# Output-bias addition in the GNN layer kernel moved from a GpSimd elementwise add to an accumulating DMA on the GpSimd queue, with its semaphore counts and waits

A Trainium2 kernel in raw Bass, reviewed for correctness before it was run.

## The reference

~~~python
import numpy as np
import jax
import jax.numpy as jnp
def _softmax(x, axis=-1):
    return jax.nn.softmax(x, axis=axis)
def _gelu(x):
    return jax.nn.gelu(x, approximate=True)
def _silu(x):
    return jax.nn.silu(x)
def _sigmoid(x):
    return jax.nn.sigmoid(x)
def _layernorm(x, axis=-1, eps=1e-05):
    m = jnp.mean(x, axis=axis, keepdims=True)
    v = jnp.var(x, axis=axis, keepdims=True)
    return (x - m) / jnp.sqrt(v + eps)
def _scatter_add(tgt, idx, src, axis=0):
    return tgt.at[idx].add(src)
def _segment_sum(src, seg, n):
    return jax.ops.segment_sum(src, seg, n)
kernel_name = 'mk_adj_preln_d1_adj_r2_1bf779'
def setup_inputs(seed: int=0):
    np.random.seed(seed)
    _w = jnp.asarray
    def _rec_inputs():
        import jax
        import jax.numpy as jnp
        _gk = jax.random.key(seed)
        x = 0.0002141 + 1 * jax.random.normal(jax.random.fold_in(_gk, 1), (128, 64, 384), jnp.float32)
        _a = jax.random.bernoulli(jax.random.fold_in(_gk, 2), 0.125, (128, 64, 64))
        _a = jnp.logical_or(_a, jnp.swapaxes(_a, -1, -2))
        _a = jnp.logical_or(_a, jnp.eye(64, dtype=bool))
        adj = _a.astype(jnp.int32)
        return (x, adj)
    x, adj = _rec_inputs()
    def _L0_gnn_setup():
        import jax, jax.numpy as jnp
        import numpy as np
        B, S, HID, DEP, DS, NTYPES = (8, 128, 384, 64, 384, 45)
        NEG = -1000000000.0
        key = jax.random.key(seed)
        ks = jax.random.split(key, 10)
        sc = lambda fan_in: 1.0 / np.sqrt(fan_in)
        return {'h': jax.random.normal(ks[0], (B, S, HID), dtype=jnp.float32), 'dep_type_matrix': jax.random.randint(ks[1], (B, S, S), 0, NTYPES), 'dep_emb_table': jax.random.normal(ks[2], (NTYPES, DEP), dtype=jnp.float32), 'W1_w': jax.random.normal(ks[3], (HID + DEP, DS), dtype=jnp.float32) * sc(HID + DEP), 'W1_b': jnp.zeros((DS,), dtype=jnp.float32), 'W2_w': jax.random.normal(ks[4], (HID + DEP, DS), dtype=jnp.float32) * sc(HID + DEP), 'W2_b': jnp.zeros((DS,), dtype=jnp.float32), 'gcn_w': jax.random.normal(ks[5], (HID, HID), dtype=jnp.float32) * sc(HID), 'gcn_b': jnp.zeros((HID,), dtype=jnp.float32), 'Wo_w': jax.random.normal(ks[6], (DS, HID), dtype=jnp.float32) * sc(DS), 'Wo_b': jnp.zeros((HID,), dtype=jnp.float32)}
    _L0_gnn_all = _L0_gnn_setup()
    _L0_gnn_in = {k: v for k, v in _L0_gnn_all.items() if k in ('dep_emb_table', 'W1_w', 'W1_b', 'W2_w', 'W2_b', 'gcn_w', 'gcn_b', 'Wo_w', 'Wo_b')}
    del _L0_gnn_all
    return {'x': x, 'adj': adj, 'L0_gnn_dep_emb_table': _L0_gnn_in['dep_emb_table'], 'L0_gnn_W1_w': _L0_gnn_in['W1_w'], 'L0_gnn_W1_b': _L0_gnn_in['W1_b'], 'L0_gnn_W2_w': _L0_gnn_in['W2_w'], 'L0_gnn_W2_b': _L0_gnn_in['W2_b'], 'L0_gnn_gcn_w': _L0_gnn_in['gcn_w'], 'L0_gnn_gcn_b': _L0_gnn_in['gcn_b'], 'L0_gnn_Wo_w': _L0_gnn_in['Wo_w'], 'L0_gnn_Wo_b': _L0_gnn_in['Wo_b']}
def reference(x, adj, L0_gnn_dep_emb_table, L0_gnn_W1_w, L0_gnn_W1_b, L0_gnn_W2_w, L0_gnn_W2_b, L0_gnn_gcn_w, L0_gnn_gcn_b, L0_gnn_Wo_w, L0_gnn_Wo_b):
    import jax
    import jax.numpy as jnp
    def _L0_gnn_ref(h, dep_type_matrix, dep_emb_table, W1_w, W1_b, W2_w, W2_b, gcn_w, gcn_b, Wo_w, Wo_b):
        import jax, jax.numpy as jnp
        import numpy as np
        B, S, HID, DEP, DS, NTYPES = (8, 128, 384, 64, 384, 45)
        NEG = -1000000000.0
        adj = dep_type_matrix != 0
        dep_emb = dep_emb_table[dep_type_matrix]
        hi_t = jnp.einsum('bid,de->bie', h, W1_w[:HID])[:, :, None, :] + jnp.einsum('bijd,de->bije', dep_emb, W1_w[HID:]) + W1_b
        hj_t = jnp.einsum('bjd,de->bje', h, W2_w[:HID])[:, None, :, :] + jnp.einsum('bijd,de->bije', dep_emb, W2_w[HID:]) + W2_b
        relevance = jnp.sum(hi_t * hj_t, axis=-1)
        masked = jnp.where(adj, relevance, NEG)
        A = jax.nn.softmax(masked, axis=2)
        h_syn = h
        for _ in range(1):
            aggregated = jnp.einsum('bij,bjd->bid', A, h_syn)
            h_syn = jax.nn.relu(aggregated @ gcn_w + gcn_b)
        return h_syn @ Wo_w + Wo_b
    h = jnp.maximum(_layernorm(x, axis=-1), 0.0)
    x = x + _L0_gnn_ref(h, adj, L0_gnn_dep_emb_table, L0_gnn_W1_w, L0_gnn_W1_b, L0_gnn_W2_w, L0_gnn_W2_b, L0_gnn_gcn_w, L0_gnn_gcn_b, L0_gnn_Wo_w, L0_gnn_Wo_b)
    return x
_drawn_inputs = setup_inputs
def setup_inputs(seed=0):
    import zlib
    import numpy as np
    out = dict(_drawn_inputs(seed))
    spreads = {'L0_gnn_W1_b': (0.0, 0.1),
     'L0_gnn_W2_b': (0.0, 0.1),
     'L0_gnn_gcn_b': (0.0, 0.1),
     'L0_gnn_Wo_b': (0.0, 0.1)}
    factors = {}
    for name, (base, spread) in spreads.items():
        noise = np.random.default_rng([zlib.crc32(name.encode()), seed]).standard_normal(out[name].shape)
        drawn = base * np.exp(spread * noise) if base else spread * noise
        out[name] = jnp.asarray(drawn.astype(out[name].dtype))
    for name, factor in factors.items():
        out[name] = (out[name] * factor).astype(out[name].dtype)
    return out
~~~

## The kernel before

This version passed the check below.

Parts that the change does not touch are left out, as marked.

~~~python
import concourse.bass as bass
from concourse import mybir
from contextlib import ExitStack
def gnn_layer_program(nc, x, adj, emb, W1, b1, W2, b2, gcn_w, gcn_b, Wo, bo, out):
    f32, f16, i32 = mybir.dt.float32, mybir.dt.float16, mybir.dt.int32
    ALU, ACT, AX = mybir.AluOpType, mybir.ActivationFunctionType, mybir.AxisListType
    ABSMAX, MAX = bass.bass_isa.ReduceOp.absmax, bass.bass_isa.ReduceOp.max
    P = 128
    GRAPHS, S, D = x.shape
    NT, DE = emb.shape
    DC = D // P
    KT = 4
    GT = P // S
    N = KT * P
    HALF = GRAPHS // GT // 2
    NSUP = GRAPHS * S // N
    EDGE = 1
    EPS = 1e-5
    HIDDEN = 2.0 ** 100
    H_SCALE = 2.0 ** 10
    W_TOP = 2.0 ** 13
    PROJ = 2.0 ** -18
    A_SCALE = 2.0 ** 14
    Z_DOWN = 2.0 ** -14
    Y_SCALE = H_SCALE * PROJ
    S_SCALE = Y_SCALE * H_SCALE
    TINY = 2.0 ** -40
    EXP_MASK = 0x7F800000
    EXP_FLIP = 254 << 23
    COEF_STEPS = 20
    TYPED = range(EDGE + 1, NT)
# ... lines 32 to 35 left out
    with ctx:
        def sb(name, shape, dt=f32):
            return ctx.enter_context(nc.sbuf_tensor(name, shape, dt))
        def sem(name):
            return ctx.enter_context(nc.semaphore(name))
# ... lines 41 to 44 left out
        gcn_raw = sb("gcn_raw", [P, DC, D + 1])
        bo_all = sb("bo_all", [P, 1, D])
        ident = sb("ident", [P, P])
        ident16 = sb("ident16", [P, P], f16)
# ... lines 49 to 53 left out
        QUARTERS = 4
# ... lines 55 to 75 left out
        wo_lo = sb("wo_lo", [P, DC, D], f16)
        x_all = sb("x_all", [P, NSUP, KT, D])
        adj_all = sb("adj_all", [P, NSUP * KT, S], i32)[:, :, :]
        bias_all = adj_all.bitcast(f32)
        w1_raw, w2_raw, w1T, w2T = (x_all[:, NSUP - 4 + n, 0:DC, :] for n in range(4))
        m_raw = x_all[:, NSUP - 5, 0:DC, :]
        product, q_row = (x_all[:, NSUP - 4 + n, DC, :] for n in (0, 1))
        w1_dep, w2_dep = (x_all[0:DE + 1, NSUP - 4 + n, DC, :] for n in (2, 3))
        wo_raw = x_all[:, NSUP - 10, 0:DC, :]
        stats6 = sb("stats6", [P, KT, 6])
        var_d = sb("var_d", [P, KT])[:, :]
# ... lines 87 to 119 left out
        excess = z32[:, :, :].rearrange("p c n -> p (c n)")[:, 0:2 * HALF // QUARTERS * S]\
                 .rearrange("p (t j) -> p t j", j=S)
        ty_x, ty_h, ty_hT_flat, ty_misc = (x_all[:, NSUP - 8 + n, :, :].rearrange("p k d -> p (k d)")
                                           for n in range(4))
        ty_x = ty_x.rearrange("p (k d) -> p k d", k=KT)
# ... lines 125 to 135 left out
        ty_pqT = sb("ty_pqT", [P, DC, NT])
        ty_vec = x_all[:, NSUP - 9, 0, 0:2 * DC * NT].rearrange("p (v c n) -> p v c n", v=2, c=DC)
        ty_pq = sb("ty_pq", [P, NT])
        ty_value = sb("ty_value", [P, NT])
        ty_row = x_all[:, NSUP - 9, 1, 0:KT * NT].rearrange("p (k n) -> p k n", k=KT)
        ty_stats6 = sb("ty_stats6", [P, KT, 6])
        ty_ln_mul = sb("ty_ln_mul", [P, KT])[:, :]
        ty_ln_add = sb("ty_ln_add", [P, KT])[:, :]
        bank = [ctx.enter_context(nc.psum_tensor(f"bank{i}", [P, 512], f32)) for i in range(8)]
        G_BANK, Z_BANK, HG_BANK, O_BANK = (0, 1, 2), (3, 4, 5), (0, 1, 2, 0), (3, 4, 5, 2)
        LAST_Z_BANK = (0, 1, 6)
        score_bank = bank[6][:, :].rearrange("p (k g j) -> p k g j", k=KT, g=GT)
        attT_bank = bank[7][:, :].bitcast(f16)[:, 0:N].rearrange("p (k g i) -> p k g i", k=KT, g=GT)
        names = """score_copied summed masked hg_moved attT_copied last_z_split attT_cleared ident16_made weighted
# ... lines 150 to 153 left out
            m_scale_ready m_high m_split gw_high gw_split gw_vector wo_high wo_split first_rows_done
            top_types top_types_all types_known consts_made bias_made stats_ready coef_ready h_ready h_split
            hT_landed g_done g_copied g_high g_split hg_done hg_high hg_split dot_done s_done scored
            maxed exp_bias_ready exp_done inverted att_ready attT_done attT_high z_done z_copied z_high
            z_split o_done o_added x_biased stored ty_emb_loaded ty_pe_setup ty_dve_setup ty_free ty_loaded
            ty_stats_ready ty_coef_ready ty_h_ready ty_t_done ty_hT_ready ty_rows_done ty_rows_ready
            ty_staged ty_column_done ty_dve_step ty_equal_done ty_term_done ty_added ty_base_made row_ready""".split()
        sems = {n: sem(n) for n in names}
        (score_copied, summed, masked, hg_moved, attT_copied, last_z_split, attT_cleared, ident16_made, weighted,
# ... lines 163 to 166 left out
         m_scale_ready, m_high, m_split, gw_high, gw_split, gw_vector, wo_high, wo_split, first_rows_done,
         top_types, top_types_all, types_known, consts_made, bias_made, stats_ready, coef_ready, h_ready, h_split,
         hT_landed, g_done, g_copied, g_high, g_split, hg_done, hg_high, hg_split, dot_done, s_done,
         scored, maxed, exp_bias_ready, exp_done, inverted, att_ready, attT_done, attT_high, z_done, z_copied,
         z_high, z_split, o_done, o_added, x_biased, stored, ty_emb_loaded, ty_pe_setup, ty_dve_setup, ty_free,
         ty_loaded, ty_stats_ready, ty_coef_ready, ty_h_ready, ty_t_done, ty_hT_ready, ty_rows_done,
         ty_rows_ready, ty_staged, ty_column_done, ty_dve_step, ty_equal_done, ty_term_done, ty_added,
         ty_base_made, row_ready) = [sems[n] for n in names]
        block = ctx.enter_context(nc.Block())
        LAST = NSUP - 1
        SC_M, SC_WO, SC_GCN = 0, 1, 2
        MOVES = 16 * 2 * GT
# ... lines 179 to 182 left out
        def _(sp):
            def load_x(s):
                sp.dma_start(x_all[:, s, :, :], x_rows[s, :, :, :]).then_inc(x_loaded, 16)
            def store_out(s):
                sp.wait_ge(o_added, KT * (s + 1))
                sp.dma_start(out_rows[s, :, :, :], x_all[:, s, :, :]).then_inc(stored, 16)
            def transpose_h(s, half):
                sp.wait_ge(h_split, s + 1)
# ... lines 191 to 194 left out
            def move_hg(s):
                sp.wait_ge(hg_split, KT * (s + 1))
                if not isinstance(s, int) or s >= 1:
                    sp.wait_ge(z_done, DC * s)
                for g in range(GT):
# ... lines 200 to 233 left out
            for k in range(KT):
                sp.wait_ge(o_added, KT * LAST + k + 1)
                sp.dma_start(out_rows[LAST, :, k, :], x_all[:, LAST, k, :]).then_inc(stored, 16)
            sp.wait_ge(stored, 16 * (LAST + KT))
        @block.gpsimd
        def _(pool):
            nc.gpsimd.memset(e_col[:, :], 1.0).then_inc(e_one, 1)
            nc.gpsimd.memset(ident[:, :], 0.0).then_inc(ident_zeroed, 1)
            nc.gpsimd.memset(ones[:, :], 1.0).then_inc(ones_made, 1)
            pool.wait_ge(ident_zeroed, 1)
            nc.gpsimd.affine_select(out=ident[:, :], in_=ident[:, :], compare_op=ALU.not_equal, fill=1.0,
                                    base=0, pattern=[[-1, P]], channel_multiplier=1).then_inc(ident_made, 1)
            nc.gpsimd.memset(attT_hi[:, :, :, :], 0.0).then_inc(attT_cleared, 1)
            def coefficients(s, stats, mul, add, counted):
                mean_e, mean_o, m2_e, m2_o = (stats[:, :, n] for n in (1, 4, 2, 5))
                done = 0
                def step(dst, in0, in1, op):
                    nonlocal done
                    if done:
                        pool.wait_ge(counted, COEF_STEPS * s + done)
                    nc.gpsimd.tensor_tensor(dst, in0, in1, op).then_inc(counted, 1)
                    done += 1
                step(root_sq, mean_e, mean_o, ALU.subtract)
                step(root_sq, root_sq, root_sq, ALU.mult)
                step(root_sq, root_sq, const["spread"], ALU.mult)
                step(var_d, m2_e, m2_o, ALU.add)
                step(var_d, var_d, root_sq, ALU.add)
                step(var_d, var_d, const["d_eps"], ALU.add)
                step(root, var_d, const["minus_half"], ALU.pow)
                step(var_d, var_d, const["minus_half"], ALU.mult)
                for _ in range(2):
                    step(root_sq, root, root, ALU.mult)
                    step(root_sq, root_sq, var_d, ALU.mult)
                    step(root_sq, root_sq, const["three_halves"], ALU.add)
                    step(root, root, root_sq, ALU.mult)
                step(mul, root, const["h_scale"], ALU.mult)
                step(root_sq, mean_e, mean_o, ALU.add)
                step(root_sq, root_sq, mul, ALU.mult)
                step(add, root_sq, const["minus_half"], ALU.mult)
                assert done == COEF_STEPS
            def main_coefficients(s):
                pool.wait_ge(stats_ready, s + 1)
                if not isinstance(s, int) or s >= 1:
                    pool.wait_ge(h_ready, 2 * KT * s)
                coefficients(s, stats6, ln_mul, ln_add, coef_ready)
            pool.dma_start(bo_all[:, 0, :], bo.partition_broadcast(P)).then_inc(bo_loaded, 16)
            def g_low_parts(s):
                for c in range(DC):
                    pool.wait_ge(g_high, DC * s + c + 1)
                    nc.gpsimd.tensor_tensor(g_parts[:, c, :, 1, :], g_graphs[:, c, :, :], g_parts[:, c, :, 0, :],
                                            ALU.subtract).then_inc(g_split, 1)
            for n, value in enumerate(const_values.values()):
                nc.gpsimd.memset(const_all[:, n, :], value)
            ins = nc.gpsimd.memset(minus_edge[:, :], -float(EDGE))
            ins.then_inc(consts_made, 1)
            pool.wait_ge(consts_made, 1)
            pool.wait_ge(ident_made, 1)
            nc.gpsimd.tensor_copy(ident16[:, :], ident[:, :]).then_inc(ident16_made, 1)
            main_coefficients(0)
            pool.wait_ge(weight_peaks, 1)
            nc.gpsimd.partition_all_reduce(peak_all[:, DC + 2:DC + 3], peak_part[:, DC + 2:DC + 3], P,
                                           ABSMAX).then_inc(weight_peaks_all, 1)
            pool.wait_ge(m_peaks, DC + 1)
            nc.gpsimd.partition_all_reduce(peak_all[:, 0:DC + 1], peak_part[:, 0:DC + 1], P,
                                           ABSMAX).then_inc(m_peaks_all, 1)
            main_coefficients(1)
            pool.wait_ge(top_types, QUARTERS)
            nc.gpsimd.partition_all_reduce(top_all[:, :], top_type[:, :], P, MAX).then_inc(top_types_all, 1)
            nc.gpsimd.tensor_scalar(bias_all[:, :, :], adj_all[:, :, :], -float(EDGE), HIDDEN,
                                    ALU.add, ALU.mult).then_inc(bias_made, 1)
            with typed(pool):
                with pool.Fori(0, NSUP) as s:
                    pool.wait_ge(ty_stats_ready, s + 1)
                    coefficients(s, ty_stats6, ty_ln_mul, ty_ln_add, ty_coef_ready)
                pool.wait_ge(ty_free, NSUP + 1)
            pool.wait_ge(wo_peak, 1)
            nc.gpsimd.partition_all_reduce(peak_all[:, DC + 1:DC + 2], peak_part[:, DC + 1:DC + 2], P,
                                           ABSMAX).then_inc(wo_peak_all, 1)
            pool.wait_ge(bo_loaded, 16)
            def iteration(s, prev=True, cur=True, nxt2=True):
                if cur and prev:
                    g_low_parts(s)
                if prev:
                    for c in (range(DC) if cur else (1,)):
                        pool.wait_ge(z_high, DC * (s - 1) + c + 1)
                        nc.gpsimd.tensor_tensor(z_lo[:, c, :], z32[:, c, :], z_hi[:, c, :],
                                                ALU.subtract).then_inc(z_split, 1)
                if nxt2:
                    main_coefficients(s + 2)
                if cur:
                    pool.wait_ge(h_ready, 2 * KT * (s + 1))
                    nc.gpsimd.tensor_tensor(x_all[:, s, :, :], x_all[:, s, :, :],
                                            bo_all[:, :, :].broadcast_to([P, KT, D]),
                                            ALU.add).then_inc(x_biased, 1)
            iteration(0, prev=False)
            iteration(1)
            with pool.Fori(2, LAST - 1) as s:
                iteration(s)
            iteration(LAST - 1, nxt2=False)
            iteration(LAST, nxt2=False)
            iteration(LAST + 1, cur=False, nxt2=False)
        @block.scalar
        def _(act):
            act.dma_start(w2_raw, W2[0:D, :].rearrange("(c p) e -> p c e", p=P)).then_inc(w2_loaded, 16)
            act.wait_ge(e_one, 1)
            act.dma_start(e_col[0:DE, :], emb[EDGE, :].rearrange("(k o) -> k o", o=1)).then_inc(e_loaded, 16)
            act.dma_start(w1_dep[0:DE, :], W1[D:D + DE, :]).then_inc(dep_loaded, 16)
            act.dma_start(w1_dep[DE:DE + 1, :], b1.rearrange("(o e) -> o e", o=1)).then_inc(dep_loaded, 16)
            act.dma_start(w2_dep[0:DE, :], W2[D:D + DE, :]).then_inc(dep_loaded, 16)
            act.dma_start(w2_dep[DE:DE + 1, :], b2.rearrange("(o e) -> o e", o=1)).then_inc(dep_loaded, 16)
            act.wait_ge(ones_made, 1)
            nc.scalar.activation(warm[:, :], ones[:, 0:1], ACT.Exp)
            def normalise(s):
                act.wait_ge(coef_ready, COEF_STEPS * (s + 1))
                if not isinstance(s, int) or s >= 1:
                    act.wait_ge(h_split, s)
                    act.wait_ge(hT_landed, 16 * s)
                for k in range(KT):
                    for to in (h_tok[:, k, :], h_parts[:, k, 0, :]):
                        nc.scalar.activation(to, x_all[:, s, k, :], ACT.Relu, bias=ln_add[:, k:k + 1],
                                             scale=ln_mul[:, k:k + 1]).then_inc(h_ready, 1)
            def g_chunk_out(s, c):
                act.wait_ge(g_done, DC * s + c + 1)
                nc.scalar.activation(g32[:, c, :], bank[G_BANK[c]][:, :], ACT.Identity,
                                     bias=pair_bias[:, c:c + 1], scale=PROJ).then_inc(g_copied, 1)
            def hg_high_part(s, k):
                act.wait_ge(hg_done, KT * s + k + 1)
                nc.scalar.activation(hg_hi[:, k, :], bank[HG_BANK[k]][:, 0:D], ACT.Copy,
                                     scale=PROJ).then_inc(hg_high, 1)
            def types_excess(n):
                if n == 0:
                    act.wait_ge(consts_made, 1)
                    act.wait_ge(adj_loaded, 16)
                if n == QUARTERS // 2:
                    act.wait_ge(adj_rest_loaded, 16)
                size = 2 * HALF // QUARTERS
                if n:
                    act.wait_ge(top_types, n)
                nc.scalar.activation(excess, adj_all[:, n * size:(n + 1) * size, :], ACT.Relu,
                                     bias=minus_edge[:, 0:1], accum_out=top_type[:, n:n + 1]).then_inc(top_types, 1)
            for c in range(DC):
                act.wait_ge(w_transposed, c + 1)
                nc.scalar.activation(w1T[:, c, :], bank[c][:, 0:D], ACT.Copy).then_inc(w_copied, 1)
            for c in range(DC):
                if c == DC - 1:
                    normalise(0)
                act.wait_ge(m_done, c + 1)
                nc.scalar.activation(m_raw[:, c, :], bank[c][:, 0:D], ACT.Copy).then_inc(m_copied, 1)
            act.wait_ge(weight_scales_ready, 1)
            for c in range(DC):
                nc.scalar.activation(gw_hi[:, c, 0:D], gcn_raw[:, c, 0:D], ACT.Copy,
                                     scale=scale[:, SC_GCN:SC_GCN + 1]).then_inc(gw_high, 1)
            types_excess(0)
            types_excess(1)
            hg_high_part(0, 0)
            act.wait_ge(m_scale_ready, 1)
            for c in range(DC):
                nc.scalar.activation(m_hi[:, c, :], m_raw[:, c, :], ACT.Copy,
                                     scale=scale[:, SC_M:SC_M + 1]).then_inc(m_high, 1)
            nc.scalar.activation(gw_hi[:, :, D], pair_vec[:, 1, :], ACT.Copy,
                                 scale=scale[:, SC_M:SC_M + 1]).then_inc(gw_high, 1)
            for k in range(1, KT):
                hg_high_part(0, k)
            types_excess(2)
            g_chunk_out(0, 0)
            types_excess(3)
            g_chunk_out(0, 1)
            g_chunk_out(0, 2)
            normalise(1)
            with typed(act):
# ... lines 404 to 409 left out
                act.wait_ge(ty_free, NSUP + 1)
            def iteration(s, prev=True, prev2=True, cur=True, nxt=True, nxt2=True):
                z_bank = Z_BANK if cur else LAST_Z_BANK
                for c in range(DC):
# ... lines 414 to 416 left out
                    if c == (1 if prev2 else DC - 1) and prev:
# ... lines 418 to 420 left out
                        nc.scalar.activation(attT_parts[:, :, :, :], attT_bank[:, :, :, :],
                                             ACT.Copy).then_inc(attT_copied, 1)
                if prev and not prev2:
                    act.wait_ge(wo_scale_ready, 1)
                    nc.scalar.activation(wo_hi[:, :, :], wo_raw[:, :, :], ACT.Copy,
# ... lines 426 to 451 left out
                if cur:
                    act.wait_ge(exp_bias_ready, s + 1)
                    for k in range(KT):
                        nc.scalar.activation(scores[:, k, :], scores[:, k, :], ACT.Exp,
                                             bias=exp_bias[:, k:k + 1], scale=exp_scale[:, 0:1],
                                             accum_out=row_sum[:, k:k + 1]).then_inc(exp_done, 1)
                if nxt2 and prev:
                    normalise(s + 2)
            iteration(0, prev=False, prev2=False)
            iteration(1, prev2=False)
            with act.Fori(2, LAST - 1) as s:
                iteration(s)
            iteration(LAST - 1, nxt2=False)
            iteration(LAST, nxt=False, nxt2=False)
            iteration(LAST + 1, cur=False, nxt=False, nxt2=False)
        @block.vector
        def _(dve):
            def statistics(s):
                dve.wait_ge(x_loaded, 16 * (s + 1))
                if not isinstance(s, int) or s >= 1:
                    dve.wait_ge(coef_ready, COEF_STEPS * s)
                for k in range(KT):
                    ins = nc.vector.bn_stats(stats6[:, k, :], x_all[:, s, k, :])
                ins.then_inc(stats_ready, 1)
            def token_low(s):
                dve.wait_ge(h_ready, 2 * KT * (s + 1))
                nc.vector.tensor_tensor(h_parts[:, :, 1, :], h_tok[:, :, :], h_parts[:, :, 0, :],
                                        ALU.subtract).then_inc(h_split, 1)
# ... lines 480 to 482 left out
            def scales(lo, hi, base):
# ... lines 484 to 487 left out
                nc.vector.tensor_scalar(flip_bits[:, lo:hi], peak_bits[:, lo:hi], -1.0, float(EXP_FLIP),
                                        ALU.mult, ALU.add).then_inc(scale_step, 1)
                nc.vector.tensor_scalar(unscale[:, lo:hi], peak_bits[:, lo:hi].bitcast(f32), 1.0 / W_TOP, None,
                                        ALU.mult).then_inc(scale_step, 1)
# ... lines 492 to 498 left out
            def hg_low_part(s, k):
                dve.wait_ge(hg_high, KT * s + k + 1)
                if not isinstance(s, int) or s >= 1:
                    dve.wait_ge(hg_moved, MOVES * s)
                nc.vector.scalar_tensor_tensor(hg_lo[:, k, :], bank[HG_BANK[k]][:, 0:D], PROJ,
# ... lines 504 to 508 left out
            dve.wait_ge(e_loaded, 16)
            nc.vector.tensor_copy(e_wide[:, :], e_col[:, :].broadcast_to([DE + 1, P])).then_inc(e_widened, 1)
            dve.wait_ge(gcn_loaded, 16)
            dve.wait_ge(gcn_b_loaded, 16)
            magnitude(DC + 2, gcn_raw[:, :, :], AX.XY, weight_peaks)
            def dot(out_col, rows, vector):
                if dots_made[0]:
                    dve.wait_ge(dot_done, dots_made[0])
                nc.vector.tensor_tensor_reduce(out=product[:, :], in0=rows, in1=vector, scale=1.0, scalar=0.0,
                                               op0=ALU.mult, op1=ALU.add, accum_out=out_col).then_inc(dot_done, 1)
                dots_made[0] += 1
            dots_made = [0]
# ... lines 521 to 587 left out
            with typed(dve):
# ... lines 589 to 596 left out
                      .then_inc(ty_dve_step, 1)
                dve.wait_ge(ty_dve_step, 3)
                nc.vector.tensor_tensor(ty_pqT[:, :, :], ty_pT[:, :, :], ty_qT[:, :, :],
                                        ALU.mult).then_inc(ty_dve_setup, 1)
                dve.wait_ge(ty_pe_setup, 3)
                for n in range(2):
                    for c in range(DC):
                        at = (n * DC + c) * NT
                        nc.vector.tensor_scalar(ty_vec[:, n, c, :], bank[6][:, at:at + NT],
                                                pair_vec[:, n, c:c + 1], scale[:, SC_M:SC_M + 1],
                                                ALU.subtract, ALU.mult).then_inc(ty_dve_step, 1)
                nc.vector.tensor_scalar(ty_pq[:, :], bank[7][:, 0:NT], pq_all[:, 0:1], scale[:, SC_M:SC_M + 1],
                                        ALU.subtract, ALU.mult).then_inc(ty_dve_step, 1)
                for t in range(NT):
                    ins = nc.vector.memset(ty_value[:, t:t + 1], float(t))
                ins.then_inc(ty_dve_step, 1)
                dve.wait_ge(ty_dve_step, 2 * DC + 5)
                nc.vector.tensor_scalar(ty_vec[:, :, :, :], ty_vec[:, :, :, :], Y_SCALE, None,
                                        ALU.mult).then_inc(ty_dve_step, 1)
                nc.vector.tensor_scalar(ty_pq[:, :], ty_pq[:, :], S_SCALE, None, ALU.mult).then_inc(ty_dve_step, 1)
                dve.wait_ge(ty_dve_step, 2 * DC + 7)
                dve.wait_ge(bias_made, 1)
                nc.vector.sem_inc(ty_free, 1)
                with dve.Fori(0, NSUP) as s:
                    dve.wait_ge(ty_loaded, 32 * (s + 1))
                    here = bias_all[:, bass.ds(KT * s, KT), :]
                    nc.vector.tensor_scalar(here, ty_types, 1.0, -1.0, ALU.min, ALU.add).then_inc(ty_base_made, 1)
                    dve.wait_ge(ty_base_made, 2 * s + 1)
                    nc.vector.tensor_scalar(here, here, HIDDEN, None, ALU.mult).then_inc(ty_base_made, 1)
                    for k in range(KT):
                        ins = nc.vector.bn_stats(ty_stats6[:, k, :], ty_x[:, k, :])
                    ins.then_inc(ty_stats_ready, 1)
                    dve.wait_ge(ty_t_done, s + 1)
                    for c in range(DC):
                        ins = nc.vector.tensor_copy(ty_hT[:, c, :], bank[4 + c][:, :])
                    ins.then_inc(ty_hT_ready, 1)
                    dve.wait_ge(ty_rows_done, s + 1)
                    nc.vector.tensor_tensor(ty_row[:, :, :],
                                            bank[7][:, 0:KT * NT].rearrange("p (k t) -> p k t", k=KT),
                                            ty_pq[:, :].unsqueeze(1).broadcast_to([P, KT, NT]),
                                            ALU.add).then_inc(ty_rows_ready, 1)
                    with dve.Fori(TYPED.start, TYPED.stop) as t:
                        n = len(TYPED) * s + t - TYPED.start
                        nc.vector.tensor_copy(ty_stage, ty_vec[:, 0, :, bass.ds(t, 1)].broadcast_to([P, DC, P]))\
                          .then_inc(ty_staged, 1)
                        nc.vector.tensor_scalar(ty_equal, ty_types, ty_value[:, bass.ds(t, 1)], None,
                                                ALU.is_equal).then_inc(ty_equal_done, 1)
                        dve.wait_ge(ty_rows_ready, s + 1)
                        dve.wait_ge(ty_base_made, 2 * s + 2)
                        dve.wait_ge(ty_column_done, n + 1)
                        dve.wait_ge(ty_equal_done, n + 1)
                        for g in range(GT):
                            rows = slice(g * S, (g + 1) * S)
                            for k in range(KT):
                                at = k * P + g * S
                                nc.vector.scalar_tensor_tensor(
                                    ty_term[rows, k, :], bank[4][rows, at:at + S], ty_row[rows, k, bass.ds(t, 1)],
                                    ty_equal[rows, k, :], ALU.add, ALU.mult).then_inc(ty_term_done, 1)
                        dve.wait_ge(ty_term_done, GT * KT * (n + 1))
                        nc.vector.tensor_tensor(here, ty_term, here, ALU.add).then_inc(ty_added, 1)
                        dve.wait_ge(ty_added, n + 1)
                    nc.vector.sem_inc(ty_free, 1)
            def attention_high(s, prev2=True):
                dve.wait_ge(attT_copied, s)
                if prev2:
                    dve.wait_ge(z_done, DC * (s - 1))
                else:
                    dve.wait_ge(attT_cleared, 1)
                for g in range(GT):
                    nc.vector.tensor_copy(attT_hi[g * S:(g + 1) * S, :, g, :],
                                          attT_parts[0:S, :, g, :]).then_inc(attT_high, 1)
            def z_high_part(s, c):
                dve.wait_ge(z_copied, DC * s + c + 1)
                nc.vector.tensor_copy(z_hi[:, c, :], z32[:, c, :]).then_inc(z_high, 1)
            def add_output(s, tiles):
                dve.wait_ge(x_biased, s + 1)
                for k in tiles:
                    dve.wait_ge(o_done, KT * s + k + 1)
                    nc.vector.scalar_tensor_tensor(x_all[:, s, k, :], bank[O_BANK[k]][:, 0:D],
                                                   out_scale[:, 0:1], x_all[:, s, k, :],
                                                   ALU.mult, ALU.add).then_inc(o_added, 1)
            def iteration(s, prev=True, prev2=True, cur=True, nxt=True, nxt2=True):
                if nxt and prev2:
                    token_low(s + 1)
                for c in range(DC):
                    if cur and prev:
                        if c == 0:
                            dve.wait_ge(s_done, s)
                        g_high_part(s, c)
                    if c == (1 if prev2 else DC - 1) and prev:
                        attention_high(s, prev2)
                if prev and not prev2:
                    dve.wait_ge(wo_high, 1)
                    low_part(wo_lo[:, :, :], wo_raw[:, :, :], wo_hi[:, :, :], SC_WO).then_inc(wo_split, 1)
                if prev:
                    for c in range(DC):
                        if prev2 and c == 0:
                            dve.wait_ge(o_done, KT * (s - 1))
                        z_high_part(s - 1, c)
                if nxt2 and not prev:
                    statistics(s + 2)
                if cur:
                    if prev:
                        for k in range(KT):
                            dve.wait_ge(hg_high, KT * s + k + 1)
                            nc.vector.tensor_scalar(row_term[:, k:k + 1], bank[HG_BANK[k]][:, D:D + 1], Y_SCALE,
                                                    pq_scaled[:, 0:1], ALU.mult, ALU.add).then_inc(row_ready, 1)
                            hg_low_part(s, k)
                            if k == 0 and nxt2 and prev2:
                                statistics(s + 2)
                    else:
                        dve.wait_ge(first_rows_done, 1)
                        dve.wait_ge(scale_step, 12)
                        nc.vector.tensor_scalar(row_term[:, :], bank[7][:, 0:KT], Y_SCALE, pq_scaled[:, 0:1],
                                                ALU.mult, ALU.add).then_inc(row_ready, KT)
                    if prev and not prev2:
                        token_low(s + 1)
                        statistics(s + 2)
                    if not prev:
                        token_low(1)
                    if not prev:
                        dve.wait_ge(bias_made, 1)
                    dve.wait_ge(row_ready, KT * (s + 1))
                    for k in range(KT):
                        nc.vector.tensor_scalar(masks[:, k, :], bias_all[:, KT * s + k, :], row_term[:, k:k + 1],
                                                None, ALU.add).then_inc(masked, 1)
                    dve.wait_ge(score_copied, 2 * GT * (s + 1))
                    nc.vector.tensor_tensor(scores[:, :, :], score_parts[:, 0, :, :], score_parts[:, 1, :, :],
                                            ALU.add).then_inc(summed, 1)
                    dve.wait_ge(summed, s + 1)
                    dve.wait_ge(masked, KT * (s + 1))
                    nc.vector.tensor_tensor(scores[:, :, :], scores[:, :, :], masks[:, :, :],
                                            ALU.add).then_inc(scored, 1)
                    dve.wait_ge(scored, s + 1)
                    nc.vector.tensor_reduce(row_max[:, :], scores[:, :, :], AX.X, ALU.max).then_inc(maxed, 1)
                    dve.wait_ge(maxed, s + 1)
                    nc.vector.tensor_scalar(exp_bias[:, :], row_max[:, :], exp_nscale[:, 0:1], None,
                                            ALU.mult).then_inc(exp_bias_ready, 1)
                early = 1 if nxt else 2
                if prev:
                    add_output(s - 1, range(early))
                if not prev:
                    dve.wait_ge(wo_peak_all, 1)
                    nc.vector.tensor_scalar(peak[:, SC_WO:SC_WO + 1], peak_all[:, DC + 1:DC + 2], TINY, None,
                                            ALU.max).then_inc(scale_step, 1)
                    scales(SC_WO, SC_WO + 1, 13)
                    nc.vector.tensor_scalar(out_half[:, :], unscale[:, SC_GCN:SC_GCN + 1], 1.0 / Y_SCALE, None,
                                            ALU.mult).then_inc(wo_scale_ready, 1)
                    dve.wait_ge(wo_scale_ready, 1)
                    nc.vector.tensor_scalar(out_scale[:, :], out_half[:, :], unscale[:, SC_WO:SC_WO + 1], None,
                                            ALU.mult).then_inc(scale_step, 1)
                if cur:
# ... lines 749 to 751 left out
                    nc.vector.tensor_tensor(att[:, :, :], scores[:, :, :],
                                            row_inv[:, :].unsqueeze(2).broadcast_to([P, KT, S]),
                                            ALU.mult).then_inc(weighted, 1)
                    dve.wait_ge(weighted, s + 1)
# ... lines 756 to 780 left out
            with dve.Fori(2, LAST - 1) as s:
                iteration(s)
            iteration(LAST - 1, nxt2=False)
            iteration(LAST, nxt=False, nxt2=False)
            last_aggregation()
            add_output(LAST, range(KT))
        @block.tensor
        def _(pe):
# ... lines 789 to 902 left out
            def iteration(s, half, prev2=True, cur=True):
# ... lines 904 to 921 left out
                def aggregation():
# ... lines 923 to 927 left out
                    for c in range(DC):
                        if prev2 and cur:
                            pe.wait_ge(o_added, KT * (s - 2) + c + 1)
                        if not cur and c == 2:
                            pe.wait_ge(score_copied, 2 * GT * NSUP)
                        for k in range(KT):
# ... lines 934 to 940 left out
                        last.then_inc(z_done, 1)
                if not cur:
                    transposed_attention()
                    aggregation()
# ... lines 945 to 953 left out
                hg_tile(0)
                if not prev2:
                    transposed_attention()
                    hg_tile(1)
# ... lines 958 to 962 left out
                scores_of(s, half)
                if not prev2:
                    pe.wait_ge(wo_split, 1)
                pe.wait_ge(z_split, DC * s)
# ... lines 967 to 998 left out
_INS = ['x', 'adj', 'L0_gnn_dep_emb_table', 'L0_gnn_W1_w', 'L0_gnn_W1_b', 'L0_gnn_W2_w', 'L0_gnn_W2_b',
        'L0_gnn_gcn_w', 'L0_gnn_gcn_b', 'L0_gnn_Wo_w', 'L0_gnn_Wo_b']
def kernel(**inputs):
# ... lines 1002 to 1007 left out
    for name in _INS:
        a = _np.ascontiguousarray(inputs[name])
        arrays[f"in_{name}_dram"] = a
        args.append(nc.dram_tensor(f"in_{name}_dram", a.shape, _mybir.dt.from_np(a.dtype), kind="ExternalInput").ap())
    shape = inputs['x'].shape
    args.append(nc.dram_tensor("out_0_dram", shape, _mybir.dt.float32, kind="ExternalOutput").ap())
# ... lines 1014 to 1017 left out
~~~

## The change

The output bias `bo` has to be added to each resident x supertile before the vector engine adds the projected result. The change takes this 1536-element-per-partition add off the GpSimd cores and gives it to a DMA that accumulates the broadcast `bo_all` into `x_all[:, s, :, :]`. Completion is counted in sixteens on `x_biased`. The explicit `h_ready` wait stays only where `main_coefficients(s + 2)` does not already imply it.

~~~diff
--- before.py
+++ after.py
@@ -320,12 +320,12 @@
                                                 ALU.subtract).then_inc(z_split, 1)
                 if nxt2:
                     main_coefficients(s + 2)
                 if cur:
-                    pool.wait_ge(h_ready, 2 * KT * (s + 1))
-                    nc.gpsimd.tensor_tensor(x_all[:, s, :, :], x_all[:, s, :, :],
-                                            bo_all[:, :, :].broadcast_to([P, KT, D]),
-                                            ALU.add).then_inc(x_biased, 1)
+                    if not nxt2:
+                        pool.wait_ge(h_ready, 2 * KT * (s + 1))
+                    pool.dma_start(x_all[:, s, :, :], bo_all[:, :, :].broadcast_to([P, KT, D]),
+                                   accum_op=ALU.add).then_inc(x_biased, 16)
             iteration(0, prev=False)
             iteration(1)
             with pool.Fori(2, LAST - 1) as s:
                 iteration(s)
@@ -668,9 +668,9 @@
             def z_high_part(s, c):
                 dve.wait_ge(z_copied, DC * s + c + 1)
                 nc.vector.tensor_copy(z_hi[:, c, :], z32[:, c, :]).then_inc(z_high, 1)
             def add_output(s, tiles):
-                dve.wait_ge(x_biased, s + 1)
+                dve.wait_ge(x_biased, 16 * (s + 1))
                 for k in tiles:
                     dve.wait_ge(o_done, KT * s + k + 1)
                     nc.vector.scalar_tensor_tensor(x_all[:, s, k, :], bank[O_BANK[k]][:, 0:D],
                                                    out_scale[:, 0:1], x_all[:, s, k, :],
~~~

## The check

The check is the build for the chip, then a run in the instruction-level simulator with its race detector on. The run must end, and the outputs must be finite and agree with the reference within bounds. The ways it can end:

A. it passes
B. a data race: two accesses to the same memory (SBUF, PSUM or DRAM) that nothing orders, a PSUM bank conflict among them
C. a semaphore race: a wait that different increments can meet, or an increment or clear that is not ordered with a wait and can change what the wait sees
D. deadlock or hang: instructions wait on each other for ever, whether the build finds the cycle, the simulator stops, or the run times out
E. NaN or inf turns up in an output or on the way
F. wrong values: finite, but they differ from the reference by more than the check allows
G. a read of memory that was never written or still holds another tile's data, or an access out of bounds
H. the build refuses the kernel: no space, an operand or instruction that the hardware rules do not allow, or a check of the builder such as low-precision accumulation
I. the chip stops the program with an error

## The review, before the run

**Order before the DMA.** It rewrites `x_all[:, s]`, which `normalise(s)` reads.
- With `nxt2`, `main_coefficients(s + 2)` runs first on the same queue and waits for `h_ready >= 2 * KT * (s + 2)`. This is stronger than the removed `2 * KT * (s + 1)`.
- Without `nxt2` (s = LAST-1 and LAST) the explicit wait remains.
- `bn_stats` on supertile s finished before `stats_ready >= s + 1`, which Pool awaited earlier. The x load precedes that through `x_loaded`. Safe.

**Source.** `bo_all` is written once and covered by `pool.wait_ge(bo_loaded, 16)` before the first iteration. The zero-step KT dim is on the source, and no destination element is named twice. Safe.

**Order after the DMA.** `add_output(s)` reads and writes `x_all[:, s]` behind `x_biased`, and the store follows `o_added`. The total is 16 DMAs × 16 = 256, and the last wait is 16 * 16 = 256, so the totals agree and nothing starves.

**Form.** The accumulate is issued from GpSimd, the software path that accumulation requires. Both sides are fp32, and the [P, KT, D] shapes agree. A dynamic `s` in an SBUF address also appears in `normalise`, though not in a DMA. Some build risk remains for `accum_op` with a stride-0 source.

**Numerics.** It is the same fp32 sum x + bo.

**Other Pool state.** `z_split`, `g_split` and `coef_ready` have their own increments. `root_sq` reuse is ordered by `h_ready`, which follows `coef_ready`. No reader was found that used `x_biased` as a sign that other Pool work had finished.

**Least trusted: the meaning of an intermediate `x_biased` value.** Before, the increments were +1 from one engine in program order, so Pool running ahead was harmless. Now each +16 comes from a DMA. The Trainium skill, "DMA: Bandwidth & Descriptors", says the count is built from increments by up to 16 independent engines. It adds that two DMAs in flight on one semaphore can let the wait for the first pass on completions of the second.

So the question is whether DMA s+1 can be issued before DMA s is known complete. Pool awaits the following between the two:
- `g_high` for s+1, from `g_high_part(s + 1)` early in DVE iteration s+1.
- `z_high` for s, from `z_high_part(s, c)` in DVE iteration s+1.
- `stats_ready >= s + 4`, from `statistics(s + 3)` in DVE iteration s+1.
- `h_ready >= 2 * KT * (s + 3)`, from ACT, which does not wait on `x_biased` in any line shown.

In DVE iteration s+1, `add_output(s, range(early))` is the first wait for DMA s, and it comes after all of those. DVE iteration s did wait in `add_output(s - 1, ...)`, but only for DMA s-1. Pool itself never waits on `x_biased`. Nothing therefore orders the completion of DMA s before the issue of DMA s+1.

With s = 0: DVE iteration 1 runs `statistics(3)`, which can release Pool to issue DMA 1. DVE then executes `dve.wait_ge(x_biased, 16)`. DMAs 0 and 1 may both be in flight, and for example 12 increments from DMA 0 plus 4 from DMA 1 meet the wait. The same overlap exists in every `Fori` trip and at the tail. Actual timing probably separates the transfers, but no semaphore does.

If the wait passes early, the DVE add on `x_all[:, s, k, :]` also races the accumulate's read-modify-write. The semaphore ambiguity is the earlier finding.

The way out would be a checker that treats one DMA queue's completions as in order. The older code suggests its author did not rely on that: the adjacency halves use separate `adj_loaded` and `adj_rest_loaded`. `hg_moved` and `hT_landed` batches are serialised by producer waits. The gating of `load_x` is not shown, so this stays partly open.

Chances: A 0.22, B 0.07, C 0.61, D 0.01, E 0.01, F 0.02, G 0.01, H 0.05, I 0.00.

Forecast: C

## The result

The version failed with a semaphore race.

~~~text
SemaphoreRace: Pool (I-617) increments semaphore 183:x_biased from 16 to 32 and is not ordered after DVE (I-1617)'s wait for it >= 16, which can be met by Pool (I-563) (incremented it to 16) and also by this update: on hardware the wait may pass after either.
~~~

## The repair

A later version passed the same check. Against the failing version:

~~~diff
--- before.py
+++ after.py
@@ -312,18 +312,20 @@
             pool.wait_ge(bo_loaded, 16)
             def iteration(s, prev=True, cur=True, nxt2=True):
                 if cur and prev:
                     g_low_parts(s)
                 if prev:
                     for c in (range(DC) if cur else (1,)):
                         pool.wait_ge(z_high, DC * (s - 1) + c + 1)
                         nc.gpsimd.tensor_tensor(z_lo[:, c, :], z32[:, c, :], z_hi[:, c, :],
                                                 ALU.subtract).then_inc(z_split, 1)
+                if cur and prev:
+                    pool.wait_ge(x_biased, 16 * s)
                 if nxt2:
                     main_coefficients(s + 2)
                 if cur:
                     if not nxt2:
                         pool.wait_ge(h_ready, 2 * KT * (s + 1))
                     pool.dma_start(x_all[:, s, :, :], bo_all[:, :, :].broadcast_to([P, KT, D]),
                                    accum_op=ALU.add).then_inc(x_biased, 16)
             iteration(0, prev=False)
             iteration(1)
~~~

## Why

**Which instructions the message names.** In the code printed, `x_biased` is raised only by the new `pool.dma_start(..., accum_op=ALU.add).then_inc(x_biased, 16)`. Its first increment reaches 16 and its second goes from 16 to 32. Pool runs `iteration(0, prev=False)` and then `iteration(1)` before its `Fori`. I-563 is therefore the DMA of s = 0 and I-617 the DMA of s = 1.

The wait for >= 16 is `dve.wait_ge(x_biased, 16 * (s + 1))` in `add_output` with s = 0. DVE first reaches it in its `iteration(1)`, through `add_output(s - 1, range(early))`. Part of the DVE code is left out, so the message does not settle which call for s = 0 is I-1617.

**Why the two DMAs can overlap.** Pool issues DMA 0 and does not wait for it. Before DMA 1 it waits for:
- `g_high` of supertile 1 and `z_high` of supertile 0;
- in `main_coefficients(3)`, `stats_ready >= 4` and `h_ready >= 2 * 4 * 3 = 24`;
- its own `coef_ready` steps.

On DVE, the z halves of s = 0 come from `z_high_part(s - 1, c)` in `iteration(1)`. The `token_low(s + 1)` there waits for `h_ready` 24, and `statistics(s + 2)` raises `stats_ready` to 4. All of these stand before `add_output(s - 1, ...)` in that trip. So Pool can issue DMA 1 while DVE has not passed its wait and DMA 0 is still in flight.

**What goes wrong.** A count of 16 can then be part DMA 0 and part DMA 1, for example 12 + 4. It no longer means that DMA 0 has landed. The arithmetic `16 * (s + 1)` is correct, and the totals agree at 16 × 16 = 256.

The earlier version also let Pool run ahead of DVE's wait, and it passed. There each +1 came from Pool's own add, one after another. The change kept the one semaphore but moved the increments to DMA completions.

**The repair.** Its only change is two added lines:

`if cur and prev:` / `pool.wait_ge(x_biased, 16 * s)`

They stand ahead of DMA s in Pool's program for every s from 1 to LAST. When that wait runs, only DMAs 0 to s-1 have been issued, and they contribute at most 16s. A value of 16s therefore means that all of them are complete. DMA s+1 is held until 16(s+1), so DVE's wait for 16(s+1) can be met only by DMAs 0 to s, all landed.

This is a cure. It serialises the DMAs on the semaphore and does not hide the report. It does not place I-617 after DVE's wait, as the message's wording suggests. It places it after the completion of I-563, and the checker accepted that. It adds no cycle, because an issued DMA waits for nothing further.

**Not settled.** The report covers only the first pair. By the same code, later `Fori` trips and the tail have the same gap, but no run reported them. No run tells whether the transfers would really have overlapped in time.

## On a chip

It could do harm. The Trainium skill, "DMA: Bandwidth & Descriptors", says that a DMA's semaphore is counted up by independently finishing engines, and that two DMAs in flight on one semaphore can let the first's wait pass before its data has landed, which it reports seen on trn2. From the code, DVE would then read and rewrite `x_all[:, s, k, :]` during the accumulate, so the bias or the projected output could be lost; how often this kernel's timing would allow it is not shown.

## The review in hindsight

The forecast was right, both in the letter and in the place. The deciding step was "Pool itself never waits on `x_biased`. Nothing therefore orders the completion of DMA s before the issue of DMA s+1." The review reached it by listing the waits on other engines that Pool makes between two DMAs and finding the DVE producers ahead of `add_output` in the DVE trip. It then worked out s = 0, which is the pair the tool named, with a 12 + 4 split.

It also gave the reason the old version was safe: +1 increments from one engine in program order.

One supporting argument was weak. The separate `adj_loaded` and `adj_rest_loaded` semaphores say little about whether a checker treats DMA completions on one queue as ordered. The conclusion did not depend on them.

## What to carry to other kernels

When an engine instruction that signals a counting semaphore is replaced by a DMA, multiplying the wait thresholds by 16 may not be enough. List every wait the issuing engine makes between two successive DMAs, and check that one of them implies the earlier DMA has completed. If none does, an intermediate threshold can be met by a mixture of the two. Making the issuer wait for the earlier DMAs' full count before the next one removed the race here; the Trainium skill names another remedy, one semaphore per in-flight slot.
